# A change to a kernel

A Trainium2 kernel in raw Bass. Each change is traced through the code before it is run; then its result is given, and at the end why.

## The inputs

From the reference program:

~~~python
kernel_name = 'mk_xattn_ffn_d1_seqx_r8_b7a7e5'
~~~

The reference program's inputs, by name, type and shape:

~~~text
x: float32 [4, 256, 256]
ctx_1024: float32 [4, 256, 128]
L0_xattn_in_proj_w: float32 [256, 128]
L0_xattn_conv_w: float32 [256, 1, 4]
L0_xattn_conv_b: float32 [256]
L0_xattn_x_proj_w: float32 [40, 256]
L0_xattn_dt_proj_w: float32 [256, 8]
L0_xattn_dt_proj_b: float32 [256]
L0_xattn_A_log: float32 [256, 16]
L0_xattn_D: float32 [256]
L0_ffn_w1: float32 [1024, 256]
L0_ffn_b1: float32 [1024]
L0_ffn_ln_g: float32 [1024]
L0_ffn_ln_b: float32 [1024]
L0_ffn_w2: float32 [256, 1024]
L0_ffn_b2: float32 [256]
~~~

## The kernel

This version passes the check below. Parts that the changes do not touch are left out, as marked.

~~~python
from contextlib import ExitStack
import concourse.bass as bass
from concourse import mybir
F32 = mybir.dt.float32
BF16 = mybir.dt.bfloat16
I32 = mybir.dt.int32
ACT = mybir.ActivationFunctionType
ALU = mybir.AluOpType
AX = mybir.AxisListType
P = 128
NB, L, D = 4, 256, 256
DM = 128
NS, R, TAPS = 16, 8, 4
HID = 1024
HALVES = D // P
SG = 4
GROUPS = NS // SG
UPB = HALVES * GROUPS
UNITS = NB * UPB
UW = SG * L
RING = 4
TPB = L // P
TILES = NB * TPB
KB = HID // P
HSLOTS = 4
EPS = 1e-5
LEVELS = 127.0
ROUND = 12582912.0
SMALL_E = 2.0 ** -8
C_CONV, C_CB, C_DTB, C_D, C_A = 0, TAPS, TAPS + 1, TAPS + 2, TAPS + 3
CH = C_A + NS
XM = 2 * NS + R
STEPS = ("ln1", "root1", "quant1", "turn_q1", "add_b2", "copy_q1", "mm1", "silu", "gelu", "bn2", "root2a", "norm",
         "gain", "shift", "amax2", "square", "root2b", "scales2", "scale2", "quant2", "turn_q2", "copy_q2", "mm2", "res")
LAGS = ((2, 2, 3, 3, 4, 4, 5, 6, 6, 8, 8, 9, 10, 10, 11, 11, 11, 12, 13, 13, 13, 14, 14, 15),
        (2, 2, 3, 3, 4, 4, 5, 6, 6, 8, 8, 9, 10, 10, 11, 11, 11, 12, 13, 13, 13, 14, 14, 15),
        (2, 2, 3, 3, 4, 4, 4, 5, 5, 6, 6, 7, 7, 7, 8, 8, 8, 9, 9, 10, 10, 10, 11, 12),
        (2, 2, 3, 3, 4, 4, 4, 5, 5, 6, 6, 7, 7, 7, 8, 8, 8, 9, 9, 10, 10, 10, 11, 12))
APART = (0, 0, 0, 0, 0, 0, 0, 0, 0, 0, 0, 0, 1, 1, 1, 1, 1, 1, 1, 1, 1, 1, 1, 1)
DTLAG = {"xdbl": 0, "copy_xd": 1, "dtraw": 1, "dt_bias": 2, "dt_neg": 3, "dt_exp": 3, "dt_series": 3, "dt_mask": 4,
         "dt_sum": 4}
VECTOR = ("dt_neg", "dt_mask", "dt_sum", "ln1", "quant1", "bn2", "gain", "amax2", "scales2", "res")
SCALAR = ("copy_xd", "dt_bias", "dt_exp", "copy_q1", "silu", "gelu", "norm", "square", "scale2", "copy_q2")
POOL = ("dt_series", "root1", "add_b2", "root2a", "shift", "root2b", "quant2")
PER_TILE = ("mm1", "silu", "gelu", "bn2", "root2a", "norm", "gain", "shift", "amax2", "square", "root2b", "scales2",
            "scale2", "quant2", "turn_q2", "copy_q2", "mm2", "res")
def schedule():
    vec, act, pool, pe = {}, {}, {}, {}
    def put(table, at, *work):
        table.setdefault(at, []).append(work)
    def place(step, at, i):
        table = vec if step in VECTOR else act if step in SCALAR else pool if step in POOL else pe
        put(table, at, step, i)
    for b in range(1, NB):
        for step, lag in DTLAG.items():
            place(step, UPB * (b - 1) + lag, b)
    put(pool, 0, "z_root", 0)
    put(act, 1, "sum_weights", 0)
    put(act, 1, "sum_weights", 1)
    put(pe, 2, "wsum", 0)
    put(vec, 3, "wmean", 0)
    put(act, 0, "silu_u", 1)
    put(act, 4, "silu_u", 2)
    put(act, 4, "silu_u", 3)
    for b in range(NB):
        put(act, 4, "silu_z", b)
    put(act, 5, "weights", 0)
    put(act, 6, "weights", 1)
    put(vec, 6, "weights", 0)
    put(vec, 7, "weights", 1)
    for b in range(NB):
        for h in range(HALVES):
            e = UPB * b + GROUPS * (h + 1)
            put(vec, e + 1, "gate", 2 * b + h)
            put(pe, e + 1, "turn_y", 2 * b + h)
            put(vec, e + 2, "x1", 2 * b + h)
        e = UPB * (b + 1)
        for step, lag, apart in zip(STEPS, LAGS[b], APART):
            if step in PER_TILE:
                for i in range(TPB):
                    place(step, e + lag + i * apart, TPB * b + i)
            else:
                place(step, e + lag, b)
    order = {"gate": -3, "turn_y": -2, "x1": -1}
    for table in (vec, pe):
        for works in table.values():
            works.sort(key=lambda w: order.get(w[0], 0))
    return vec, act, pool, pe, UNITS + max(LAGS[-1]) + 2
def mixer_ffn(nc, x, ctxT, inwT, xprojT, dtpT, chan, taps, w1T, w2T, rows, ident, spread, out):
    vec_at, act_at, pool_at, pe_at, END = schedule()
    with ExitStack() as ctx:
        def sb(name, shape, dt=F32):
            return ctx.enter_context(nc.sbuf_tensor(name, shape, dt))
        def sem(name):
            return ctx.enter_context(nc.semaphore(name))
# ... lines 96 to 100 left out
        inw_taps = taps_sb
        xproj_sb = sb("xproj_sb", [P, HALVES, XM])
        dtp_sb = sb("dtp_sb", [XM, D])
        chan_sb = sb("chan_sb", [P, HALVES, CH])
        id_f = sb("id_f", [P, P])
        id_b = sb("id_b", [P, P], BF16)
        ones = sb("ones", [P, P])
        cv = sb("cv", [P, HALVES, NB, L])
        u = cv
        dt = sb("dt", [P, HALVES, NB, L])
        dtu = sb("dtu", [P, HALVES, NB, L])
        negA = sb("negA", [P, HALVES, NS])
        xd = sb("xd", [XM, NB, L])
        sp_v, sp_e, sp_ln, sp_mask, sp_ser = (sb(n, [P, HALVES, L]) for n in ("sp_v", "sp_e", "sp_ln", "sp_mask", "sp_ser"))
        bc = sb("bc", [P, GROUPS, 2, SG, L])
        dA = sb("dA", [P, RING, UW])
        dBu = sb("dBu", [P, RING, UW])
        st = sb("st", [P, RING, UW])
        yg = sb("yg", [P, 2, L])
        w1q = sb("w1q", [P, HALVES, HID], BF16)
        w2q = sb("w2q", [P, KB, D], BF16)
        rows_sb = sb("rows_sb", [P, 3 * HID + D])
        w_raw = sb("w_raw", [P, 2, 2048])
        hid = w_raw[:, :, :].rearrange("p a (b n) -> p (a b) n", b=2)
        xc = sb("xc", [P, TPB, D])
        q1 = sb("q1", [P, TPB, D], BF16)
        q1T = sb("q1T", [P, TPB, HALVES, P], BF16)
        diag = sb("diag", [P, 2, P])
        q2 = sb("q2", [P, 2, HID], BF16)
        q2T = sb("q2T", [P, 2, KB, P], BF16)
        junk = sb("junk", [P, HID], BF16)
        res = sb("res", [P, 2, D])
# ... lines 133 to 142 left out
        wmean = sb("wmean", [P, 2, 2])
        m_half = sb("m_half", [P, 8])
        ps = ctx.enter_context(nc.psum_tensor("ps", [P, 8 * 512], F32))
        def bank(n, k=1):
            return ps[:, n * 512:(n + k) * 512]
        yacc = bank(0)[:, 0:L]
# ... lines 149 to 167 left out
        dt_ser, dt_step, dt_cp = sem("dt_ser"), sem("dt_step"), sem("dt_cp")
        dbu_done, exp_done, scanned, prod_done, summed = (
            sem(n) for n in ("dbu_done", "exp_done", "scanned", "prod_done", "summed"))
# ... lines 171 to 173 left out
        q1_scaled, q1_done, q1_turned, q1T_done, b2_added = (
            sem(n) for n in ("q1_scaled", "q1_done", "q1_turned", "q1T_done", "b2_added"))
# ... lines 176 to 178 left out
        amax2_done, sq_done, root2b_step, sc2_step, w_done, q2_done, q2_turned, q2T_done, mm2_done, res_done = (
            sem(n) for n in ("amax2_done", "sq_done", "root2b_step", "sc2_step", "w_done", "q2_done",
                             "q2_turned", "q2T_done", "mm2_done", "res_done"))
        def where(k):
            return k // UPB, k // GROUPS % HALVES, k % GROUPS
# ... lines 184 to 195 left out
            def store(t):
                sp.wait_ge(res_done, t + 1)
                sp.dma_start(out[t // TPB, t % TPB * P:(t % TPB + 1) * P, :], res[:, t % 2, :])\
                    .then_inc(out_done[t % 2], 16)
# ... lines 200 to 218 left out
        def _(pe):
# ... lines 220 to 222 left out
            for h in range(HALVES):
                mm = nc.tensor.matmul(xin[0][:, h * L:(h + 1) * L], inw_sb[:, h * P:(h + 1) * P], ctx_sb[:, 0:L],
                                      start=True, stop=True)
            mm.then_inc(xin_ready, 1)
            def convolve(b):
                pe.wait_ge(in_ctx, 16)
                pe.wait_ge(taps_scaled, 1)
                for h in range(HALVES):
                    for s in range(TAPS):
                        mm = nc.tensor.matmul(xin[b][:, h * L + s:(h + 1) * L], inw_taps[:, s, h * P:(h + 1) * P],
                                              ctx_sb[:, b * L:(b + 1) * L - s], start=s == 0, stop=s == TAPS - 1)
                mm.then_inc(xin_ready, 1)
            def xdbl(b):
                if b == 0:
                    pe.wait_ge(in_proj, 16)
                else:
                    pe.wait_ge(dt_v, HALVES * b)
                pe.wait_ge(u_ready, b + 1)
                for h in range(HALVES):
                    mm = nc.tensor.matmul(head[0:XM, 0:L], xproj_sb[:, h, :], u[:, h, b, :], start=h == 0, stop=h == 1)
                mm.then_inc(xdbl_ready, 1)
            def dtraw(b):
                if b == 0:
                    pe.wait_ge(in_dtp, 16)
                pe.wait_ge(xd_copied, b + 1)
                for h in range(HALVES):
                    mm = nc.tensor.matmul(head[:, h * L:(h + 1) * L], dtp_sb[2 * NS:XM, h * P:(h + 1) * P],
                                          xd[2 * NS:XM, b, :], start=True, stop=True)
                mm.then_inc(dtraw_ready, 1)
            def sum_states(k):
                b, h, ng = where(k)
                if ng == 0 and k:
                    pe.wait_ge(gate_step, 2 * (k // GROUPS) - 1)
                pe.wait_ge(prod_done, k + 1)
                for i in range(SG):
                    mm = nc.tensor.matmul(yacc, id_f[:, :], st[:, k % RING, i * L:(i + 1) * L],
                                          start=ng == 0 and i == 0, stop=ng == GROUPS - 1 and i == SG - 1)
                mm.then_inc(summed, 1)
            def wsum(_):
                pe.wait_ge(wabs_done, 2)
                pe.wait_ge(consts_set, 1)
                nc.tensor.matmul(bank(6)[:, 0:2], ones[:, :], wabs[:, :], start=True, stop=True).then_inc(wsum_ready, 1)
            def turn_y(g):
                pe.wait_ge(gate_step, 2 * g + 2)
                if g:
                    pe.wait_ge(x1_half, g)
                if made[0]:
                    pe.wait_ge(res_done, made[0])
                for i in range(TPB):
                    mm = nc.tensor.transpose(yT[:, i * P:(i + 1) * P], yg[:, g % 2, i * P:(i + 1) * P], id_f[:, :])
                mm.then_inc(y_turned, 1)
                turned[0] = g + 1
            def turn_q1(b):
                pe.wait_ge(q1_done, b + 1)
                if b == 0:
                    pe.wait_ge(id_cast, 1)
                else:
                    pe.wait_ge(q2T_done, made_q2[0])
                for t in range(TPB):
                    for h in range(HALVES):
                        o = (t * HALVES + h) * P
                        mm = nc.tensor.transpose(tq[:, o:o + P], q1[:, t, h * P:(h + 1) * P], id_b[:, :])
                mm.then_inc(q1_turned, 1)
                made_q1[0] = b + 1
            def do_mm1(t):
                b, i = t // TPB, t % TPB
                pe.wait_ge(q1T_done, b + 1)
                pe.wait_ge(diag_done, t + 1)
                if t == 0:
                    pe.wait_ge(in_rows, 16)
                    pe.wait_ge(w_clip, 4)
                    pe.wait_ge(u_ready, NB)
                if b:
                    pe.wait_ge(silu_done, t - 1)
                for n in range(2):
                    c = slice(n * 512, (n + 1) * 512)
                    nc.tensor.matmul(mm1[i][:, c], diag[:, i, :], rows_sb[:, c], start=True, stop=False)
                    for k in range(HALVES):
                        mm = nc.tensor.matmul(mm1[i][:, c], q1T[:, i, k, :], w1q[:, k, c], start=False, stop=k == 1)
                mm.then_inc(mm1_done, 1)
            def turn_q2(t):
                pe.wait_ge(q2_done, t + 1)
                pe.wait_ge(q1T_done, made_q1[0])
                if t:
                    pe.wait_ge(q2T_done, t)
                for k in range(KB):
                    mm = nc.tensor.transpose(tq[:, k * P:(k + 1) * P], q2[:, t % 2, k * P:(k + 1) * P], id_b[:, :])
                mm.then_inc(q2_turned, 1)
                made_q2[0] = t + 1
            def do_mm2(t):
                pe.wait_ge(q2T_done, t + 1)
                pe.wait_ge(x1_half, turned[0])
                if t:
                    pe.wait_ge(res_done, t)
                for k in range(KB):
                    mm = nc.tensor.matmul(mm2, q2T[:, t % 2, k, :], w2q[:, k, :], start=k == 0, stop=k == KB - 1)
                mm.then_inc(mm2_done, 1)
                made[0] = t + 1
            made_q1, made_q2 = [0], [0]
# ... lines 322 to 335 left out
        def _(act):
# ... lines 337 to 339 left out
            act.dma_start(dtp_sb[2 * NS:XM, :], dtpT).then_inc(in_dtp, 16)
            act.dma_start(id_f[:, :], ident).then_inc(in_id, 16)
            def silu_u(b):
                if b == 0:
                    act.wait_ge(conv_step, 2 * TAPS)
                    nc.scalar.activation(u[:, :, b, :], cv[:, :, b, :], ACT.Silu).then_inc(u_ready, 1)
                    return
                act.wait_ge(xin_ready, b + 1)
                for h in range(HALVES):
                    ins = nc.scalar.activation(u[:, h, b, :], xin[b][:, h * L:(h + 1) * L], ACT.Silu,
                                               bias=chan_sb[:, h, C_CB:C_CB + 1])
                ins.then_inc(u_ready, 1)
            def copy_xd(b):
                act.wait_ge(xdbl_ready, b + 1)
                nc.scalar.activation(xd[:, b, :], head[0:XM, 0:L], ACT.Copy).then_inc(xd_copied, 1)
            def dt_bias(b):
                act.wait_ge(dtraw_ready, b + 1)
                if b:
                    act.wait_ge(dt_step, 3 * b)
                for h in range(HALVES):
                    nc.scalar.activation(sp_v[:, h, :], head[:, h * L:(h + 1) * L], ACT.Identity,
                                         bias=chan_sb[:, h, C_DTB:C_DTB + 1]).then_inc(dt_v, 1)
            def dt_exp(b):
                act.wait_ge(dt_negd, b + 1)
                nc.scalar.activation(sp_e[:, :, :], sp_e[:, :, :], ACT.Exp).then_inc(dt_e, 1)
                act.wait_ge(dt_e, b + 1)
                nc.scalar.activation(sp_ln[:, :, :], sp_e[:, :, :], ACT.Ln, bias=1.0).then_inc(dt_ln, 1)
            def exps(k):
                b, h, ng = where(k)
                if k == 0:
                    act.wait_ge(negA_ready, 1)
                    act.wait_ge(zeros_set, 1)
                act.wait_ge(dt_step, 3 * b + 2)
                if k >= RING:
                    act.wait_ge(scanned, k - RING + 1)
                for i in range(SG):
                    n = SG * ng + i
                    e = nc.scalar.activation(dA[:, k % RING, i * L + 1:(i + 1) * L], dt[:, h, b, 1:L], ACT.Exp,
                                             scale=negA[:, h, n:n + 1])
                e.then_inc(exp_done, 1)
            def scale_weights(i):
                act.wait_ge(wmean_step, 3)
                nc.scalar.activation(w_raw[:, i], w_raw[:, i], ACT.Identity, bias=ROUND,
                                     scale=wmean[:, i, 1:2]).then_inc(w_scaled, 1)
            def copy_q1(b):
                act.wait_ge(q1_turned, b + 1)
                if b:
                    act.wait_ge(mm1_done, TPB * b)
                nc.scalar.activation(q1T[:, :, :, :].rearrange("p t h n -> p (t h n)"), tq[:, 0:TPB * HALVES * P],
                                     ACT.Copy).then_inc(q1T_done, 1)
            def silu(t):
                i = t % TPB
                act.wait_ge(mm1_done, t + 1)
                if t == 0:
                    act.wait_ge(w_clip, 4)
                if t >= HSLOTS:
                    act.wait_ge(q2_done, t - HSLOTS + 1)
                nc.scalar.activation(hid[:, t % HSLOTS], mm1[i], ACT.Silu, scale=sm1[:, 4, i:i + 1]).then_inc(silu_done, 1)
            def gelu(t):
                act.wait_ge(silu_done, t + 1)
                nc.scalar.activation(hid[:, t % HSLOTS], hid[:, t % HSLOTS], ACT.Gelu).then_inc(gelu_done, 1)
            def norm(t):
                if t >= TILES - TPB:
                    return
                act.wait_ge(root2a_step, 3 * t + 3)
                nc.scalar.activation(hid[:, t % HSLOTS], hid[:, t % HSLOTS], ACT.Identity, bias=sm2[:, t % 2, 2:3],
                                     scale=sm2[:, t % 2, 1:2]).then_inc(norm_done, 1)
            def square(t):
                act.wait_ge(shifted, t + 1)
                if t:
                    act.wait_ge(sq_done, t)
                if t >= 2:
                    act.wait_ge(root2b_step, 2 * (t - 2) + 1)
                nc.scalar.activation(junk[:, :], hid[:, t % HSLOTS], ACT.Square,
                                     accum_out=sm2[:, t % 2, 3:4]).then_inc(sq_done, 1)
            def scale2(t):
                act.wait_ge(sc2_step, 6 * t + 3)
                act.wait_ge(amax2_done, t + 1)
                nc.scalar.activation(hid[:, t % HSLOTS], hid[:, t % HSLOTS], ACT.Identity, bias=ROUND,
                                     scale=sm2[:, t % 2, 8:9]).then_inc(w_done, 1)
            def copy_q2(t):
                act.wait_ge(q2_turned, t + 1)
                if t >= 2:
                    act.wait_ge(mm2_done, t - 1)
                nc.scalar.activation(q2T[:, t % 2].rearrange("p k n -> p (k n)"), tq, ACT.Copy).then_inc(q2T_done, 1)
            def sum_weights(i):
                act.wait_ge((in_w1, in_w2)[i], 16)
                nc.scalar.activation((w1q, w2q)[i][:, :, :].rearrange("p k n -> p (k n)"), w_raw[:, i],
                                     ACT.Abs, accum_out=wabs[:, i:i + 1]).then_inc(wabs_done, 1)
            def silu_z(b):
                act.wait_ge(z_small, 4)
                for h in range(HALVES):
                    j = h * NB + b
                    nc.scalar.activation(siluz[:, h, b, :], x_nat[:, h, b, :], ACT.Silu,
                                         bias=zr[:, 3, j:j + 1], scale=zr[:, 1, j:j + 1]).then_inc(z_ready, 1)
            work = {"silu_u": silu_u, "silu_z": silu_z, "sum_weights": sum_weights, "copy_xd": copy_xd, "dt_bias": dt_bias, "dt_exp": dt_exp,
                    "weights": scale_weights, "copy_q1": copy_q1, "silu": silu, "gelu": gelu, "norm": norm,
                    "square": square, "scale2": scale2, "copy_q2": copy_q2}
            silu_u(0)
            copy_xd(0)
            nc.scalar.preload_act_table_set("natural_log_exp_and_others")
            act.wait_ge(in_chan, 16)
            nc.scalar.activation(negA[:, :, :], chan_sb[:, :, C_A:CH], ACT.Exp).then_inc(expA_done, 1)
            dt_bias(0)
            dt_exp(0)
            exps(0)
            exps(1)
            exps(2)
            for k in range(END):
                if k + 3 < UNITS:
                    exps(k + 3)
                for name, i in act_at.get(k, []):
                    work[name](i)
        @block.gpsimd
        def _(pool):
            ts, tt = nc.gpsimd.tensor_scalar, nc.gpsimd.tensor_tensor
            nc.gpsimd.memset(ones[:, :], 1.0)
            nc.gpsimd.memset(dA[:, :, :].rearrange("p r (s l) -> p (r s) l", l=L)[:, :, 0:1], 0.0).then_inc(zeros_set, 1)
            nc.gpsimd.memset(m_half[:, :], -0.5).then_inc(consts_set, 1)
            pool.wait_ge(expA_done, 1)
            ts(negA[:, :, :], negA[:, :, :], -1.0, None, ALU.mult).then_inc(negA_ready, 1)
            def z_root(_):
                pool.wait_ge(z_aggr, HALVES * NB)
                pool.wait_ge(consts_set, 1)
                ts(zr[:, 0, :], zmv[:, :, 1], EPS, None, ALU.add).then_inc(z_small, 1)
                pool.wait_ge(z_small, 1)
                tt(zr[:, 1, :], zr[:, 0, :], m_half[:, :], ALU.pow).then_inc(z_small, 1)
                pool.wait_ge(z_small, 2)
                tt(zr[:, 2, :], zr[:, 1, :], zmv[:, :, 0], ALU.mult).then_inc(z_small, 1)
                pool.wait_ge(z_small, 3)
                ts(zr[:, 3, :], zr[:, 2, :], -1.0, None, ALU.mult).then_inc(z_small, 1)
            def dt_series(b):
                pool.wait_ge(dt_e, b + 1)
                if b:
                    pool.wait_ge(dt_step, 3 * b)
                ts(sp_ser[:, :, :], sp_e[:, :, :], -0.5, 1.0, ALU.mult, ALU.add).then_inc(dt_ser, 1)
                pool.wait_ge(dt_ser, 2 * b + 1)
                tt(sp_ser[:, :, :], sp_ser[:, :, :], sp_e[:, :, :], ALU.mult).then_inc(dt_ser, 1)
            def prod(k):
                b, h, ng = where(k)
                pool.wait_ge(bc_in[ng], 16 * (b + 1))
                pool.wait_ge(scanned, k + 1)
                s = st[:, k % RING, :]
                tt(s, s, bc[:, ng, 1].rearrange("p s l -> p (s l)"), ALU.mult).then_inc(prod_done, 1)
            def root1(b):
                pool.wait_ge(mv1_done, TPB * (b + 1))
                if b:
                    pool.wait_ge(sc1_step, 6 * b)
                ts(sm1[:, 0, :], mv1[:, :, 1], 1.0 + EPS, EPS * EPS, ALU.mult, ALU.add).then_inc(root1_step, 1)
                pool.wait_ge(root1_step, 2 * b + 1)
                tt(sm1[:, 1, :], sm1[:, 0, :], m_half[:, 0:TPB], ALU.pow).then_inc(root1_step, 1)
            def add_b2(b):
                pool.wait_ge(xc_done, TPB * (b + 1))
                if b == 0:
                    pool.wait_ge(in_rows, 16)
                tt(x_nat[:, :, b, :], x_nat[:, :, b, :],
                   rows_sb[:, 3 * HID:3 * HID + D].unsqueeze(1).to_broadcast([P, TPB, D]), ALU.add).then_inc(b2_added, 1)
            def root2a(t):
                s = sm2[:, t % 2, :]
                pool.wait_ge(mv2_done, t + 1)
                if t >= 2:
                    pool.wait_ge(norm_done, t - 1)
                ts(s[:, 0:1], mv2[:, t % 2, 1:2], EPS, None, ALU.add).then_inc(root2a_step, 1)
                pool.wait_ge(root2a_step, 3 * t + 1)
                tt(s[:, 1:2], s[:, 0:1], m_half[:, 0:1], ALU.pow).then_inc(root2a_step, 1)
                pool.wait_ge(root2a_step, 3 * t + 2)
                ts(s[:, 2:3], mv2[:, t % 2, 0:1], s[:, 1:2], -1.0, ALU.mult, ALU.mult).then_inc(root2a_step, 1)
            def shift(t):
                if t >= TILES - TPB:
                    return
                h = hid[:, t % HSLOTS]
                pool.wait_ge(gained, t + 1)
                tt(h, h, rows_sb[:, 2 * HID:3 * HID], ALU.add).then_inc(shifted, 1)
            def root2b(t):
                s = sm2[:, t % 2, :]
                pool.wait_ge(sq_done, t + 1)
                if t >= 2:
                    pool.wait_ge(sc2_step, 6 * (t - 1))
                ts(s[:, 4:5], s[:, 3:4], 1.0 / HID, EPS, ALU.mult, ALU.add).then_inc(root2b_step, 1)
                pool.wait_ge(root2b_step, 2 * t + 1)
                tt(s[:, 5:6], s[:, 4:5], m_half[:, 0:1], ALU.pow).then_inc(root2b_step, 1)
            def quant2(t):
                pool.wait_ge(w_done, t + 1)
                if t >= 2:
                    pool.wait_ge(q2_turned, t - 1)
                ts(q2[:, t % 2, :], hid[:, t % HSLOTS], 1.0, -ROUND, ALU.mult, ALU.add).then_inc(q2_done, 1)
            work = {"z_root": z_root, "dt_series": dt_series, "root1": root1, "add_b2": add_b2, "root2a": root2a, "shift": shift,
                    "root2b": root2b, "quant2": quant2}
            for k in range(END):
                if k < UNITS:
                    prod(k)
                for name, i in pool_at.get(k, []):
                    work[name](i)
        @block.vector
        def _(dve):
            ts, tt, stt = nc.vector.tensor_scalar, nc.vector.tensor_tensor, nc.vector.scalar_tensor_tensor
            def conv(b):
                n = 0
                dve.wait_ge(xin_ready, b + 1)
                for s in range(TAPS):
                    for h in range(HALVES):
# ... lines 541 to 548 left out
                        ins.then_inc(conv_step, 1)
            def dt_neg(b):
                dve.wait_ge(dt_v, HALVES * (b + 1))
                if b:
                    dve.wait_ge(dt_step, 3 * b)
                stt(out=sp_e[:, :, :], in0=sp_v[:, :, :], scalar=-1.0, in1=sp_v[:, :, :], op0=ALU.mult,
                    op1=ALU.min).then_inc(dt_negd, 1)
            def dt_mask(b):
                dve.wait_ge(dt_e, b + 1)
                ts(sp_mask[:, :, :], sp_e[:, :, :], SMALL_E, None, ALU.is_lt).then_inc(dt_step, 1)
                if b == 0:
                    ts(sp_ser[:, :, :], sp_e[:, :, :], -0.5, 1.0, ALU.mult, ALU.add).then_inc(dt_ser, 1)
                    dve.wait_ge(dt_ser, 1)
                    tt(sp_ser[:, :, :], sp_ser[:, :, :], sp_e[:, :, :], ALU.mult).then_inc(dt_ser, 1)
            def dt_sum(b):
                dve.wait_ge(dt_step, 3 * b + 1)
                dve.wait_ge(dt_ln, b + 1)
                dve.wait_ge(dt_ser, 2 * b + 2)
                flat = "p h l -> p (h l)"
                nc.vector.copy_predicated(sp_ln[:, :, :].rearrange(flat), sp_mask[:, :, :].rearrange(flat).bitcast(I32),
                                          sp_ser[:, :, :].rearrange(flat)).then_inc(dt_cp, 1)
                dve.wait_ge(dt_cp, b + 1)
                stt(out=dt[:, :, b, :], in0=sp_v[:, :, :], scalar=0.0, in1=sp_ln[:, :, :], op0=ALU.max,
                    op1=ALU.add).then_inc(dt_step, 1)
                dve.wait_ge(dt_step, 3 * b + 2)
                tt(dtu[:, :, b, :], dt[:, :, b, :], u[:, :, b, :], ALU.mult).then_inc(dt_step, 1)
            def mult(k):
                b, h, ng = where(k)
                dve.wait_ge(bc_in[ng], 16 * (b + 1))
                if ng == 0 and h == 0:
                    dve.wait_ge(dt_step, 3 * b + 3)
                if k >= RING:
                    dve.wait_ge(scanned, k - RING + 1)
                tt(dBu[:, k % RING, :].rearrange("p (s l) -> p s l", s=SG),
                   dtu[:, h, b, :].unsqueeze(1).to_broadcast([P, SG, L]), bc[:, ng, 0], ALU.mult).then_inc(dbu_done, 1)
            def scan(k):
                dve.wait_ge(dbu_done, k + 1)
                dve.wait_ge(exp_done, k + 1)
                if k >= RING:
                    dve.wait_ge(summed, k - RING + 1)
                nc.vector.tensor_tensor_scan(st[:, k % RING, :], dA[:, k % RING, :], dBu[:, k % RING, :], 0.0,
                                             ALU.mult, ALU.add).then_inc(scanned, 1)
            def clip_weights(i):
                n = 2 * i
                q = (w1q if i == 0 else w2q)[:, :, :].rearrange("p k n -> p (k n)")
                dve.wait_ge(w_scaled, i + 1)
                ts(w_raw[:, i], w_raw[:, i], ROUND, -1.0, ALU.subtract, ALU.max).then_inc(w_clip, 1)
                dve.wait_ge(w_clip, n + 1)
                ts(q, w_raw[:, i], 1.0, None, ALU.min).then_inc(w_clip, 1)
            def gate(g):
                b, h = g // 2, g % 2
                y = yg[:, g % 2, :]
                dve.wait_ge(summed, GROUPS * (g + 1))
                if g >= 2:
                    dve.wait_ge(y_turned, g - 1)
                stt(out=y, in0=u[:, h, b, :], scalar=chan_sb[:, h, C_D:C_D + 1], in1=yacc, op0=ALU.mult,
                    op1=ALU.add).then_inc(gate_step, 1)
                dve.wait_ge(gate_step, 2 * g + 1)
                dve.wait_ge(z_ready, HALVES * NB)
                tt(y, y, siluz[:, h, b, :], ALU.mult).then_inc(gate_step, 1)
            def add_x1(g):
                b, h = g // 2, g % 2
                dve.wait_ge(y_turned, g + 1)
                tt(x_nat[:, :, b, h * P:(h + 1) * P], x_nat[:, :, b, h * P:(h + 1) * P],
                   yT.rearrange("p (t d) -> p t d", t=TPB), ALU.add).then_inc(x1_half, 1)
            def ln1(b):
                dve.wait_ge(x1_half, 2 * b + 2)
                for i in range(TPB):
                    nc.vector.bn_stats(stats[:, 8 + i, :], x_nat[:, i, b, :]).then_inc(bn1_done, 1)
                if b:
                    dve.wait_ge(root1_step, 2 * b)
                for i in range(TPB):
                    dve.wait_ge(bn1_done, TPB * b + i + 1)
                    nc.vector.bn_aggr(mv1[:, i, :], stats[:, 8 + i, :]).then_inc(mv1_done, 1)
                for i in range(TPB):
                    dve.wait_ge(mv1_done, TPB * b + i + 1)
                    ts(xc[:, i, :], x_nat[:, i, b, :], mv1[:, i, 0:1], None, ALU.subtract).then_inc(xc_done, 1)
                dve.wait_ge(xc_done, TPB * (b + 1))
                nc.vector.tensor_reduce(amax1[:, :], xc[:, :, :], AX.X, ALU.max, apply_absolute_value=True)\
# ... lines 628 to 655 left out
            def bn2(t):
                dve.wait_ge(gelu_done, t + 1)
                o = 10 + 2 * (t % 2)
                for i in range(2):
                    nc.vector.bn_stats(stats[:, o + i, :], hid[:, t % HSLOTS, 512 * i:512 * (i + 1)]).then_inc(bn2_done, 1)
                dve.wait_ge(bn2_done, 2 * t + 2)
                if t >= 2:
                    dve.wait_ge(root2a_step, 3 * (t - 1))
                nc.vector.bn_aggr(mv2[:, t % 2, :], stats[:, o:o + 2, :].rearrange("p a b -> p (a b)")).then_inc(mv2_done, 1)
            def gain(t):
                h = hid[:, t % HSLOTS]
                if t >= TILES - TPB:
# ... lines 668 to 672 left out
                    stt(out=h, in0=h, scalar=sm2[:, t % 2, 1:2], in1=rows_sb[:, 2 * HID:3 * HID], op0=ALU.mult,
                        op1=ALU.add).then_inc(shifted, 1)
                    return
                dve.wait_ge(norm_done, t + 1)
                tt(h, h, rows_sb[:, HID:2 * HID], ALU.mult).then_inc(gained, 1)
            def do_amax2(t):
                dve.wait_ge(shifted, t + 1)
                if t >= 2:
                    dve.wait_ge(sc2_step, 6 * (t - 1))
                nc.vector.tensor_reduce(am2[:, t % 2:t % 2 + 1], hid[:, t % HSLOTS], AX.X, ALU.max,
                                        apply_absolute_value=True).then_inc(amax2_done, 1)
            def scales2(t):
                n, s = 6 * t, [sm2[:, t % 2, j:j + 1] for j in range(12)]
                dve.wait_ge(amax2_done, t + 1)
                if t >= 2:
                    dve.wait_ge(w_done, t - 1)
                    dve.wait_ge(res_done, t - 1)
                ts(s[6], am2[:, t % 2:t % 2 + 1], 1.0 / LEVELS, None, ALU.mult).then_inc(sc2_step, 1)
                dve.wait_ge(sc2_step, n + 1)
                nc.vector.reciprocal(s[7], s[6]).then_inc(sc2_step, 1)
                dve.wait_ge(sc2_step, n + 2)
                dve.wait_ge(root2b_step, 2 * t + 2)
                stt(out=s[8], in0=s[5], scalar=LEVELS / EPS, in1=s[7], op0=ALU.mult, op1=ALU.min).then_inc(sc2_step, 1)
                tt(s[9], s[6], s[5], ALU.mult).then_inc(sc2_step, 1)
                dve.wait_ge(sc2_step, n + 4)
                ts(s[10], s[9], EPS / LEVELS, wmean[:, 1, 0:1], ALU.max, ALU.mult).then_inc(sc2_step, 1)
                dve.wait_ge(sc2_step, n + 5)
                dve.sem_inc(sc2_step, 1)
            def result(t):
                b, i = t // TPB, t % TPB
                dve.wait_ge(mm2_done, t + 1)
                dve.wait_ge(b2_added, b + 1)
                if t >= 2:
                    dve.wait_ge(out_done[t % 2], 16 * (t // 2))
                stt(out=res[:, t % 2, :], in0=mm2, scalar=sm2[:, t % 2, 10:11], in1=x_nat[:, i, b, :],
                    op0=ALU.mult, op1=ALU.add).then_inc(res_done, 1)
            def z_norm(_):
                dve.wait_ge(in_x, 16 * HALVES)
                for j in range(HALVES * NB):
                    nc.vector.bn_stats(stats[:, j, :], x_nat[:, j // NB, j % NB, :]).then_inc(z_stats, 1)
                for j in range(HALVES * NB):
                    dve.wait_ge(z_stats, j + 1)
                    nc.vector.bn_aggr(zmv[:, j, :], stats[:, j, :]).then_inc(z_aggr, 1)
            def mean_weights(_):
                dve.wait_ge(wsum_ready, 1)
                for i in range(2):
                    ts(wmean[:, i, 0:1], bank(6)[:, i:i + 1], 1.0 / (HID * D), EPS, ALU.mult, ALU.max)\
                        .then_inc(wmean_step, 1)
                dve.wait_ge(wmean_step, 2)
                nc.vector.reciprocal(wmean[:, :, 1], wmean[:, :, 0]).then_inc(wmean_step, 1)
            dve.wait_ge(in_chan, 16)
            conv(0)
            dve.wait_ge(in_taps, 16)
            dve.wait_ge(in_inw, 16)
            tt(inw_taps[:, :, :], taps_sb[:, :, :], inw_sb[:, :].unsqueeze(1).to_broadcast([P, TAPS, D]), ALU.mult)\
                .then_inc(taps_scaled, 1)
            z_norm(0)
            dt_neg(0)
            dve.wait_ge(in_id, 16)
            nc.vector.tensor_copy(id_b[:, :], id_f[:, :]).then_inc(id_cast, 1)
            dt_mask(0)
            dt_sum(0)
            mult(0)
            work = {"z_norm": z_norm, "wmean": mean_weights, "conv": conv, "dt_neg": dt_neg, "dt_mask": dt_mask, "dt_sum": dt_sum, "weights": clip_weights,
                    "gate": gate, "x1": add_x1, "ln1": ln1, "quant1": quant1, "bn2": bn2, "gain": gain,
                    "amax2": do_amax2, "scales2": scales2, "res": result}
            for k in range(END):
                if k + 1 < UNITS:
                    mult(k + 1)
                if k < UNITS:
                    scan(k)
                for name, i in vec_at.get(k, []):
                    work[name](i)
def kernel(x, ctx_1024, L0_xattn_in_proj_w, L0_xattn_conv_w, L0_xattn_conv_b, L0_xattn_x_proj_w,
# ... lines 747 to 751 left out
    def halves(a):
        return np.ascontiguousarray(a.reshape(HALVES, P, -1).transpose(1, 0, 2))
# ... lines 754 to 772 left out
    args = [nc.dram_tensor(n, a.shape, mybir.dt.from_np(a.dtype), kind="ExternalInput").ap() for n, a in data.items()]
    spread = nc.dram_tensor("spread", (NB, 2 * NS, L), F32, kind="Internal").ap()
    out = nc.dram_tensor("out", (NB, L, D), F32, kind="ExternalOutput").ap()
# ... lines 776 to 779 left out
~~~

## The check

Each version is built for the chip and then run in the instruction-level simulator with its race detector on. The run must end, and the outputs must be finite and agree with the reference within bounds. A version can fail by a data race, a semaphore race, a deadlock, NaN or inf, wrong values, a read of memory that it has not written, or a refusal by the build. The simulator fills memory that was never written with NaN and refuses most reads of bytes that still belong to an earlier tile.

## Change 1, to the kernel above

~~~diff
--- before.py
+++ after.py
@@ -18,7 +18,8 @@
 UPB = HALVES * GROUPS
 UNITS = NB * UPB
 UW = SG * L
-RING = 4
+DA_RING, DBU_RING, ST_RING = 6, 2, 6
+AHEAD = 5
 TPB = L // P
 TILES = NB * TPB
 KB = HID // P
@@ -37,11 +38,16 @@
         (2, 2, 3, 3, 4, 4, 4, 5, 5, 6, 6, 7, 7, 7, 8, 8, 8, 9, 9, 10, 10, 10, 11, 12),
         (2, 2, 3, 3, 4, 4, 4, 5, 5, 6, 6, 7, 7, 7, 8, 8, 8, 9, 9, 10, 10, 10, 11, 12))
 APART = (0, 0, 0, 0, 0, 0, 0, 0, 0, 0, 0, 0, 1, 1, 1, 1, 1, 1, 1, 1, 1, 1, 1, 1)
+GATE = (1, 1, 2)
 DTLAG = {"xdbl": 0, "copy_xd": 1, "dtraw": 1, "dt_bias": 2, "dt_neg": 3, "dt_exp": 3, "dt_series": 3, "dt_mask": 4,
          "dt_sum": 4}
-VECTOR = ("dt_neg", "dt_mask", "dt_sum", "ln1", "quant1", "bn2", "gain", "amax2", "scales2", "res")
-SCALAR = ("copy_xd", "dt_bias", "dt_exp", "copy_q1", "silu", "gelu", "norm", "square", "scale2", "copy_q2")
-POOL = ("dt_series", "root1", "add_b2", "root2a", "shift", "root2b", "quant2")
+EARLY = {("z_root", 0): 0, ("silu_u", 1): 0, ("sum_weights", 0): 1, ("sum_weights", 1): 1, ("wsum", 0): 2,
+         ("wmean", 0): 3, ("silu_u", 2): 4, ("silu_u", 3): 4, ("silu_z", 0): 4, ("silu_z", 1): 4, ("silu_z", 2): 4,
+         ("silu_z", 3): 4, ("scale_weights", 0): 5, ("scale_weights", 1): 6, ("clip_weights", 0): 6,
+         ("clip_weights", 1): 7}
+VECTOR = ("wmean", "clip_weights", "dt_neg", "dt_mask", "dt_sum", "ln1", "quant1", "bn2", "gain", "amax2", "scales2", "res")
+SCALAR = ("silu_u", "sum_weights", "silu_z", "scale_weights", "copy_xd", "dt_bias", "dt_exp", "copy_q1", "silu", "gelu", "norm", "square", "scale2", "copy_q2")
+POOL = ("z_root", "dt_series", "root1", "add_b2", "root2a", "shift", "root2b", "quant2")
 PER_TILE = ("mm1", "silu", "gelu", "bn2", "root2a", "norm", "gain", "shift", "amax2", "square", "root2b", "scales2",
             "scale2", "quant2", "turn_q2", "copy_q2", "mm2", "res")
 def schedule():
@@ -54,26 +60,14 @@
     for b in range(1, NB):
         for step, lag in DTLAG.items():
             place(step, UPB * (b - 1) + lag, b)
-    put(pool, 0, "z_root", 0)
-    put(act, 1, "sum_weights", 0)
-    put(act, 1, "sum_weights", 1)
-    put(pe, 2, "wsum", 0)
-    put(vec, 3, "wmean", 0)
-    put(act, 0, "silu_u", 1)
-    put(act, 4, "silu_u", 2)
-    put(act, 4, "silu_u", 3)
-    for b in range(NB):
-        put(act, 4, "silu_z", b)
-    put(act, 5, "weights", 0)
-    put(act, 6, "weights", 1)
-    put(vec, 6, "weights", 0)
-    put(vec, 7, "weights", 1)
+    for (step, i), at in EARLY.items():
+        place(step, at, i)
     for b in range(NB):
         for h in range(HALVES):
             e = UPB * b + GROUPS * (h + 1)
-            put(vec, e + 1, "gate", 2 * b + h)
-            put(pe, e + 1, "turn_y", 2 * b + h)
-            put(vec, e + 2, "x1", 2 * b + h)
+            put(vec, e + GATE[0], "gate", 2 * b + h)
+            put(pe, e + GATE[1], "turn_y", 2 * b + h)
+            put(vec, e + GATE[2], "x1", 2 * b + h)
         e = UPB * (b + 1)
         for step, lag, apart in zip(STEPS, LAGS[b], APART):
             if step in PER_TILE:
@@ -107,15 +101,15 @@
         ones = sb("ones", [P, P])
         cv = sb("cv", [P, HALVES, NB, L])
         u = cv
-        dt = sb("dt", [P, HALVES, NB, L])
-        dtu = sb("dtu", [P, HALVES, NB, L])
+        dt = sb("dt", [P, HALVES, 2, L])
+        dtu = sb("dtu", [P, HALVES, 2, L])
         negA = sb("negA", [P, HALVES, NS])
         xd = sb("xd", [XM, NB, L])
         sp_v, sp_e, sp_ln, sp_mask, sp_ser = (sb(n, [P, HALVES, L]) for n in ("sp_v", "sp_e", "sp_ln", "sp_mask", "sp_ser"))
         bc = sb("bc", [P, GROUPS, 2, SG, L])
-        dA = sb("dA", [P, RING, UW])
-        dBu = sb("dBu", [P, RING, UW])
-        st = sb("st", [P, RING, UW])
+        dA = sb("dA", [P, DA_RING, UW])
+        dBu = sb("dBu", [P, DBU_RING, UW])
+        st = sb("st", [P, ST_RING, UW])
         yg = sb("yg", [P, 2, L])
         w1q = sb("w1q", [P, HALVES, HID], BF16)
         w2q = sb("w2q", [P, KB, D], BF16)
@@ -255,7 +249,7 @@
                     pe.wait_ge(gate_step, 2 * (k // GROUPS) - 1)
                 pe.wait_ge(prod_done, k + 1)
                 for i in range(SG):
-                    mm = nc.tensor.matmul(yacc, id_f[:, :], st[:, k % RING, i * L:(i + 1) * L],
+                    mm = nc.tensor.matmul(yacc, id_f[:, :], st[:, k % ST_RING, i * L:(i + 1) * L],
                                           start=ng == 0 and i == 0, stop=ng == GROUPS - 1 and i == SG - 1)
                 mm.then_inc(summed, 1)
             def wsum(_):
@@ -286,7 +280,6 @@
                 made_q1[0] = b + 1
             def do_mm1(t):
                 b, i = t // TPB, t % TPB
-                pe.wait_ge(q1T_done, b + 1)
                 pe.wait_ge(diag_done, t + 1)
                 if t == 0:
                     pe.wait_ge(in_rows, 16)
@@ -294,9 +287,11 @@
                     pe.wait_ge(u_ready, NB)
                 if b:
                     pe.wait_ge(silu_done, t - 1)
-                for n in range(2):
-                    c = slice(n * 512, (n + 1) * 512)
+                cols = [slice(n * 512, (n + 1) * 512) for n in range(2)]
+                for c in cols:
                     nc.tensor.matmul(mm1[i][:, c], diag[:, i, :], rows_sb[:, c], start=True, stop=False)
+                pe.wait_ge(q1T_done, b + 1)
+                for c in cols:
                     for k in range(HALVES):
                         mm = nc.tensor.matmul(mm1[i][:, c], q1T[:, i, k, :], w1q[:, k, c], start=False, stop=k == 1)
                 mm.then_inc(mm1_done, 1)
@@ -370,11 +365,11 @@
                     act.wait_ge(negA_ready, 1)
                     act.wait_ge(zeros_set, 1)
                 act.wait_ge(dt_step, 3 * b + 2)
-                if k >= RING:
-                    act.wait_ge(scanned, k - RING + 1)
+                if k >= DA_RING:
+                    act.wait_ge(scanned, k - DA_RING + 1)
                 for i in range(SG):
                     n = SG * ng + i
-                    e = nc.scalar.activation(dA[:, k % RING, i * L + 1:(i + 1) * L], dt[:, h, b, 1:L], ACT.Exp,
+                    e = nc.scalar.activation(dA[:, k % DA_RING, i * L + 1:(i + 1) * L], dt[:, h, b % 2, 1:L], ACT.Exp,
                                              scale=negA[:, h, n:n + 1])
                 e.then_inc(exp_done, 1)
             def scale_weights(i):
@@ -413,6 +408,8 @@
                 nc.scalar.activation(junk[:, :], hid[:, t % HSLOTS], ACT.Square,
                                      accum_out=sm2[:, t % 2, 3:4]).then_inc(sq_done, 1)
             def scale2(t):
+                if t >= TILES - TPB:
+                    return
                 act.wait_ge(sc2_step, 6 * t + 3)
                 act.wait_ge(amax2_done, t + 1)
                 nc.scalar.activation(hid[:, t % HSLOTS], hid[:, t % HSLOTS], ACT.Identity, bias=ROUND,
@@ -433,7 +430,7 @@
                     nc.scalar.activation(siluz[:, h, b, :], x_nat[:, h, b, :], ACT.Silu,
                                          bias=zr[:, 3, j:j + 1], scale=zr[:, 1, j:j + 1]).then_inc(z_ready, 1)
             work = {"silu_u": silu_u, "silu_z": silu_z, "sum_weights": sum_weights, "copy_xd": copy_xd, "dt_bias": dt_bias, "dt_exp": dt_exp,
-                    "weights": scale_weights, "copy_q1": copy_q1, "silu": silu, "gelu": gelu, "norm": norm,
+                    "scale_weights": scale_weights, "copy_q1": copy_q1, "silu": silu, "gelu": gelu, "norm": norm,
                     "square": square, "scale2": scale2, "copy_q2": copy_q2}
             silu_u(0)
             copy_xd(0)
@@ -442,12 +439,11 @@
             nc.scalar.activation(negA[:, :, :], chan_sb[:, :, C_A:CH], ACT.Exp).then_inc(expA_done, 1)
             dt_bias(0)
             dt_exp(0)
-            exps(0)
-            exps(1)
-            exps(2)
+            for k in range(AHEAD):
+                exps(k)
             for k in range(END):
-                if k + 3 < UNITS:
-                    exps(k + 3)
+                if k + AHEAD < UNITS:
+                    exps(k + AHEAD)
                 for name, i in act_at.get(k, []):
                     work[name](i)
         @block.gpsimd
@@ -479,7 +475,7 @@
                 b, h, ng = where(k)
                 pool.wait_ge(bc_in[ng], 16 * (b + 1))
                 pool.wait_ge(scanned, k + 1)
-                s = st[:, k % RING, :]
+                s = st[:, k % ST_RING, :]
                 tt(s, s, bc[:, ng, 1].rearrange("p s l -> p (s l)"), ALU.mult).then_inc(prod_done, 1)
             def root1(b):
                 pool.wait_ge(mv1_done, TPB * (b + 1))
@@ -519,6 +515,8 @@
                 pool.wait_ge(root2b_step, 2 * t + 1)
                 tt(s[:, 5:6], s[:, 4:5], m_half[:, 0:1], ALU.pow).then_inc(root2b_step, 1)
             def quant2(t):
+                if t >= TILES - TPB:
+                    return
                 pool.wait_ge(w_done, t + 1)
                 if t >= 2:
                     pool.wait_ge(q2_turned, t - 1)
@@ -568,25 +566,28 @@
                 nc.vector.copy_predicated(sp_ln[:, :, :].rearrange(flat), sp_mask[:, :, :].rearrange(flat).bitcast(I32),
                                           sp_ser[:, :, :].rearrange(flat)).then_inc(dt_cp, 1)
                 dve.wait_ge(dt_cp, b + 1)
-                stt(out=dt[:, :, b, :], in0=sp_v[:, :, :], scalar=0.0, in1=sp_ln[:, :, :], op0=ALU.max,
+                if b >= 2:
+                    dve.wait_ge(exp_done, UPB * (b - 1))
+                    dve.wait_ge(dbu_done, UPB * (b - 1))
+                stt(out=dt[:, :, b % 2, :], in0=sp_v[:, :, :], scalar=0.0, in1=sp_ln[:, :, :], op0=ALU.max,
                     op1=ALU.add).then_inc(dt_step, 1)
                 dve.wait_ge(dt_step, 3 * b + 2)
-                tt(dtu[:, :, b, :], dt[:, :, b, :], u[:, :, b, :], ALU.mult).then_inc(dt_step, 1)
+                tt(dtu[:, :, b % 2, :], dt[:, :, b % 2, :], u[:, :, b, :], ALU.mult).then_inc(dt_step, 1)
             def mult(k):
                 b, h, ng = where(k)
                 dve.wait_ge(bc_in[ng], 16 * (b + 1))
                 if ng == 0 and h == 0:
                     dve.wait_ge(dt_step, 3 * b + 3)
-                if k >= RING:
-                    dve.wait_ge(scanned, k - RING + 1)
-                tt(dBu[:, k % RING, :].rearrange("p (s l) -> p s l", s=SG),
-                   dtu[:, h, b, :].unsqueeze(1).to_broadcast([P, SG, L]), bc[:, ng, 0], ALU.mult).then_inc(dbu_done, 1)
+                if k >= DBU_RING:
+                    dve.wait_ge(scanned, k - DBU_RING + 1)
+                tt(dBu[:, k % DBU_RING, :].rearrange("p (s l) -> p s l", s=SG),
+                   dtu[:, h, b % 2, :].unsqueeze(1).to_broadcast([P, SG, L]), bc[:, ng, 0], ALU.mult).then_inc(dbu_done, 1)
             def scan(k):
                 dve.wait_ge(dbu_done, k + 1)
                 dve.wait_ge(exp_done, k + 1)
-                if k >= RING:
-                    dve.wait_ge(summed, k - RING + 1)
-                nc.vector.tensor_tensor_scan(st[:, k % RING, :], dA[:, k % RING, :], dBu[:, k % RING, :], 0.0,
+                if k >= ST_RING:
+                    dve.wait_ge(summed, k - ST_RING + 1)
+                nc.vector.tensor_tensor_scan(st[:, k % ST_RING, :], dA[:, k % DA_RING, :], dBu[:, k % DBU_RING, :], 0.0,
                                              ALU.mult, ALU.add).then_inc(scanned, 1)
             def clip_weights(i):
                 n = 2 * i
@@ -695,6 +696,13 @@
                 stt(out=s[8], in0=s[5], scalar=LEVELS / EPS, in1=s[7], op0=ALU.mult, op1=ALU.min).then_inc(sc2_step, 1)
                 tt(s[9], s[6], s[5], ALU.mult).then_inc(sc2_step, 1)
                 dve.wait_ge(sc2_step, n + 4)
+                if t >= TILES - TPB:
+                    h = hid[:, t % HSLOTS]
+                    dve.wait_ge(sq_done, t + 1)
+                    ts(h, h, s[8], ROUND, ALU.mult, ALU.add).then_inc(w_done, 1)
+                    dve.wait_ge(w_done, t + 1)
+                    dve.wait_ge(q2_turned, t - 1)
+                    ts(q2[:, t % 2, :], h, ROUND, None, ALU.subtract).then_inc(q2_done, 1)
                 ts(s[10], s[9], EPS / LEVELS, wmean[:, 1, 0:1], ALU.max, ALU.mult).then_inc(sc2_step, 1)
                 dve.wait_ge(sc2_step, n + 5)
                 dve.sem_inc(sc2_step, 1)
@@ -733,7 +741,7 @@
             dt_mask(0)
             dt_sum(0)
             mult(0)
-            work = {"z_norm": z_norm, "wmean": mean_weights, "conv": conv, "dt_neg": dt_neg, "dt_mask": dt_mask, "dt_sum": dt_sum, "weights": clip_weights,
+            work = {"z_norm": z_norm, "wmean": mean_weights, "conv": conv, "dt_neg": dt_neg, "dt_mask": dt_mask, "dt_sum": dt_sum, "clip_weights": clip_weights,
                     "gate": gate, "x1": add_x1, "ln1": ln1, "quant1": quant1, "bn2": bn2, "gain": gain,
                     "amax2": do_amax2, "scales2": scales2, "res": result}
             for k in range(END):
~~~

### Trace

1. The hunks, in order.
 - Constants: `RING = 4` becomes `DA_RING, DBU_RING, ST_RING = 6, 2, 6`, with `AHEAD = 5`.
 - Schedule tables: new `GATE` and `EARLY`; the VECTOR, SCALAR and POOL lists grow; `DTLAG` stays as it was.
 - `schedule()`: the hand-written `put` calls become a loop over `EARLY`; gate, turn_y and x1 use `GATE`.
 - SBUF: `dt` and `dtu` shrink from NB to 2 batches; dA, dBu and st are resized.
 - `sum_states` and `prod`: `st` is indexed by `ST_RING`.
 - `do_mm1`: the wait on `q1T_done` moves behind the diag matmuls.
 - `exps`: `DA_RING` and `b % 2`.
 - `scale2` and `quant2`: early return for t >= 6.
 - ACT work keys are renamed; the ACT prologue and loop run `AHEAD` units ahead instead of 3.
 - `dt_sum`, `mult`, `scan`: waits on `exp_done` and `dbu_done`, and new ring indices.
 - `scales2`: DVE now does the scaling and quantising for t = 6, 7, touching `w_done`, `q2_done`, hid and q2.
 - DVE work key renamed.

2. Space. UW is 1024, so one ring slot is 4096 bytes per partition. dA gains 8192, dBu loses 8192, st gains 8192. `dt` and `dtu` were 2*4*256*4 = 8192 bytes each and are now 4096 each, losing 8192 together. The net is zero bytes.

3. `EARLY` against the removed `put` calls. z_root is in POOL and lands at pool 0. silu_u(1) goes to ACT 0, sum_weights to ACT 1, wsum falls through to PE 2, and wmean goes to VECTOR 3. scale_weights goes to ACT 5 and 6, clip_weights to VECTOR 6 and 7. Trips match the old ones, and both renamed keys appear in their `work` tables. `GATE` (1, 1, 2) equals the old literals. This is a refactoring only.

4. Is a `dt` slot overwritten while exps still reads it? `dt_sum(2)` writes slot 0, last read by units 0 to 7. `dve.wait_ge(exp_done, UPB * (b - 1))` asks for 8, the increment of unit 7's last activation. For b = 3 it asks for 16, covering units 8 to 15. The DVE read of dt by the older `dtu` product is covered by `dve.wait_ge(dt_step, 3 * b + 1)`, which counts past the third step of every earlier batch. `dtu` slot 0 is read by mult 0 to 7, and `dbu_done` >= 8 closes that.

5. Rings. mult(2) reuses dBu slot 0 behind `scanned` >= 1. On DVE, trip k issues mult(k+1) then scan(k); mult(k+1) needs `scanned` >= k, which scan(k-1) of the previous trip gives, so two slots do not stall. exps(6) reuses dA slot 0 behind `scanned` >= 1. scan(6) reuses st slot 0 behind `summed` >= 1, which sum_states(0) gives after prod(0). Are column-0 zeros present in the two new dA slots? The memset covers `dA[:, :, :]` as a whole, and exps(0) waits on `zeros_set`; later ACT instructions follow that wait in the queue. Nothing is left unwritten.

6. `AHEAD = 5` against the delta chain. What feeds the first unit of a new batch? UPB = 2*4 = 8, so unit 8 has b = 1, h = 0, ng = 0. `exps(8)` executes `act.wait_ge(dt_step, 3 * b + 2)`, that is dt_step >= 5.
 The ACT prologue issues exps(0) to exps(4). Trip 0 issues exps(5), trip 1 exps(6), trip 2 exps(7), and trip 3 exps(8). Their slots: exps(6) needs `scanned` >= 1, exps(7) >= 2, exps(8) >= 3; scans 0 to 2 need only exp_done up to 3 and can run.

7. Where does dt_step come from? Batch 0 gives three increments: one in `dt_mask(0)`, two in `dt_sum(0)`. The fourth is in `dt_mask(1)`, behind `dve.wait_ge(dt_e, b + 1)`, i.e. dt_e >= 2. The fifth is the stt in `dt_sum(1)`, behind `dve.wait_ge(dt_ln, b + 1)`, i.e. dt_ln >= 2.
 dt_e and dt_ln are incremented in `dt_exp` alone among the printed lines, one each per batch. So dt_e = 2 and dt_ln = 2 need `dt_exp(1)`.

8. When does ACT reach `dt_exp(1)`? `place(step, UPB * (b - 1) + lag, b)` with lag 3 and b = 1 gives trip 3, and "dt_exp" is in SCALAR. In the ACT loop the body of one trip is `exps(k + AHEAD)` first, then `for name, i in act_at.get(k, [])`. Trip 3 therefore issues exps(8), then dt_exp(1).
 ACT stands at exps(8) waiting for dt_step >= 5 while dt_step is at most 3, since dt_mask(1) on DVE trip 4 waits for dt_e = 2. The dt_exp(1) that would raise dt_e is behind exps(8) in the same queue. The Trainium skill gives each engine one instruction stream with its own program counter and describes ScalarE's queue as strict FIFO, so dt_exp(1) cannot pass the wait.

9. Is the arithmetic off by one? With the former lead of 3, exps(8) was issued on trip 5, after dt_exp(1) on trip 3; dt_mask and dt_sum sat on DVE trip 4. That order is consistent. A lead of 4 would put exps(8) on trip 4, still behind dt_exp(1). A lead of 5 puts it on the same trip and ahead of dt_exp(1). `DTLAG` shows "dt_exp": 3 as an unchanged context line, and no other printed ACT path calls dt_exp(1); the prologue calls only `dt_exp(0)`.

10. Could DVE make the missing progress another way? DVE trips 0 to 3 run mult 1 to 4 and scans 0 to 3; trip 4 runs mult(5) and scan(4), then blocks in dt_mask(1). Pool blocks in dt_series(1) on trip 3, at `pool.wait_ge(dt_e, b + 1)`, also for dt_e = 2. No clear or extra increment of dt_step appears. The cycle is exps(8) -> dt_sum(1) -> dt_exp(1) -> exps(8), fixed by issue order, so timing does not matter.

11. Remaining places, briefly. In `do_mm1` the diag matmuls go first, guarded by diag_done, `in_rows` and `silu_done`; q1T is read only after its wait. Both banks stay open, but each chunk of 512 fp32 columns is its own 2 KiB bank, so one `start` does not clear the other's bits.

12. The tail in `scales2`, t = 6: can its `w_done` increment be mistaken for ACT's? DVE first waits `sq_done` >= 7; square(6) is on ACT trip 40, scale2(5) on trip 24 + 9 + 1 = 34, so ACT's sixth increment is earlier in its FIFO. `q2_done` comes from Pool for t = 5 on trip 35, ahead of root2b(6) on trip 40, which DVE awaits. `s[8]` is covered by sc2_step >= n + 4. No fault follows, and this code comes long after trip 3.

13. Weighing. The rings, the halved dt and dtu, the matmul reordering and the tail all close. The wait in exps(8) is certain on every schedule and is met at ACT trip 3, before any output is stored. The forecast is a deadlock: ACT waits for dt_step 5 with dt_exp(1) queued behind it, and DVE and Pool wait for dt_e 2.

Verdict before the run: it deadlocks (chance of passing: 3 in 100).

### Result

The version deadlocked.

~~~text
DeadlockException: Deadlock detected!
simulate(): machine quiescent with 6 timeline(s) still parked — deadlock:
  Core 0: ACT waits for DVE, DVE waits for ACT.
  Core 0: ACT is stuck at I-750 (EventSemaphore, just before kernel.py:372): dt_step (Sem145) is 3 and must be >= 5. DVE I-1447 (TensorScalarPtr, kernel.py:556) would add 1, but DVE is stuck at it; 8 more instructions would add to it.
  Core 0: DVE is stuck at I-1447 (TensorScalarPtr, kernel.py:556): dt_e (Sem142) is 1 and must be >= 2. ACT I-756 (Activation, kernel.py:359) would add 1, but comes 5 instructions after I-750, where ACT is stuck; 2 more instructions would add to it.
  Core 0: PL is stuck at I-1097 (EventSemaphore, just before kernel.py:471): dt_e (Sem142) is 1 and must be >= 2. ACT I-756 (Activation, kernel.py:359) would add 1, but comes 5 instructions after I-750, where ACT is stuck; 2 more instructions would add to it.
  Core 0: SP is stuck at I-72 (DMACopy, kernel.py:203): prod_done (Sem150) is 4 and must be >= 5. PL I-1103 (TensorTensor, kernel.py:479) would add 1, but comes 4 instructions after I-1097, where PL is stuck; 27 more instructions would add to it.
  Core 0: PE is stuck at I-206 (EventSemaphore, just before kernel.py:252): gate_step (Sem152) is 0 and must be >= 1. DVE I-1463 (TensorScalarPtr, kernel.py:605) would add 1, but comes 9 instructions after I-1447, where DVE is stuck; 15 more instructions would add to it.
~~~

## Trying a fix

Steps 7 to 9 found this fault: I-750 is the `exps(8)` wait, with dt_step 3 of 5, and I-756, five instructions behind it, is `dt_exp(1)`. The repair must issue `dt_exp` one trip earlier; lowering its `DTLAG` keeps `AHEAD = 5`.

~~~diff
--- before.py
+++ after.py
@@ -40,5 +40,5 @@
 APART = (0, 0, 0, 0, 0, 0, 0, 0, 0, 0, 0, 0, 1, 1, 1, 1, 1, 1, 1, 1, 1, 1, 1, 1)
 GATE = (1, 1, 2)
-DTLAG = {"xdbl": 0, "copy_xd": 1, "dtraw": 1, "dt_bias": 2, "dt_neg": 3, "dt_exp": 3, "dt_series": 3, "dt_mask": 4,
+DTLAG = {"xdbl": 0, "copy_xd": 1, "dtraw": 1, "dt_bias": 2, "dt_neg": 3, "dt_exp": 2, "dt_series": 3, "dt_mask": 4,
          "dt_sum": 4}
 EARLY = {("z_root", 0): 0, ("silu_u", 1): 0, ("sum_weights", 0): 1, ("sum_weights", 1): 1, ("wsum", 0): 2,
~~~

ACT now issues `dt_bias(1)` and `dt_exp(1)` on trip 2, before exps(8). The new risk is `dt_exp(1)` waiting for `dt_neg(1)` on DVE trip 3, but scan(3) needs only exps(3) from the prologue. For b = 2 and 3, DVE trips 11 and 19 reach `dt_neg` needing ACT work only through trips 10 and 17, and `dt_sum` follows. Buffers and waits stay the same. Left-out PE and `quant1` lines remain a smaller risk. Chance of passing: 88 in 100.

The patched version passed the check.

The run confirms that lowering the lag of `dt_exp` breaks the cycle; the patched version was not run on a chip. It cures the fault and keeps every hunk of the change, none of them tested alone. ACT now waits for `dt_neg` one trip sooner. In the forecast, "only through trips 10 and 17" is false: `dt_neg(3)` needs `dt_bias(3)`, on ACT trip 18. That the repair "must issue `dt_exp` one trip earlier" is too strong: issuing `exps(k + AHEAD)` after the `act_at` loop would also put exps(8) behind `dt_exp(1)`; that is not run.

## Why change 1 failed

A wait on an in-order engine must not stand ahead of that engine's own instruction on which the awaited increment depends. The Trainium skill calls ScalarE's queue strict FIFO; the order itself comes from the code. Before the change, `exps(k + 3)` placed the first unit of a batch two trips after that batch's `dt_exp`.

A chip would hang too, as the cycle holds for any timing; this is not run.

The trace in hindsight. Steps 6 to 8 decided it, and step 10 gave the blocked positions of DVE and Pool, with which the message agrees.

Step 11 speaks of banks of `mm1`, whose definition is left out, so that part rests on an unseen line.

The patched version passed with `AHEAD = 5`, so the rings, the halved `dt` and `dtu`, the matmul reordering and the tail in `scales2` pass the check together. A lead of 4 is not run.

To carry over. When a lead is raised on an in-order engine, find the first unit of the next batch and check that the same engine's instruction feeding its wait is still issued before it.
